# A change to a kernel

A Trainium2 kernel in Tile for eight cores. Each change is traced through the code before it is run; then its result is given, and at the end why.

## The inputs

From the reference program:

~~~python
kernel_name = 'mk_macaron_d1_jaxref_r8_fc11b5'
_drawn_inputs = setup_float32
def setup_float32(seed: int=0):
    np.random.seed(seed)
    _w = jnp.asarray
    def _L0_attn_setup():
        import math
        import jax, jax.numpy as jnp
        import numpy as np
        EMBED_DIM = 128
        NUM_HEADS = 16
        HEAD_DIM = EMBED_DIM // NUM_HEADS
        def _xavier(key, fan_in, fan_out):
            lim = math.sqrt(6.0 / (fan_in + fan_out))
            return jax.random.uniform(key, (fan_out, fan_in), jnp.float32, -lim, lim)
        key = jax.random.key(0)
        kx, kq, kk, kv, ko = jax.random.split(key, 5)
        B, L = (4, 256)
        x = jax.random.normal(kx, (B, L, EMBED_DIM), jnp.float32)
        return {'x': x, 'wq': _xavier(kq, EMBED_DIM, EMBED_DIM), 'bq': jnp.zeros((EMBED_DIM,), jnp.float32), 'wk': _xavier(kk, EMBED_DIM, EMBED_DIM), 'bk': jnp.zeros((EMBED_DIM,), jnp.float32), 'wv': _xavier(kv, EMBED_DIM, EMBED_DIM), 'bv': jnp.zeros((EMBED_DIM,), jnp.float32), 'wo': _xavier(ko, EMBED_DIM, EMBED_DIM), 'bo': jnp.zeros((EMBED_DIM,), jnp.float32)}
    _L0_attn_in = _L0_attn_setup()
    def _L0_ffn_setup():
        import jax, jax.numpy as jnp
        import numpy as np
        EMB = 128
        FF = 4 * EMB
        def _ternary(w):
            scale = jnp.maximum(jnp.mean(jnp.abs(w)), 1e-08)
            w_t = jnp.clip(jnp.round(w / scale), -1.0, 1.0)
            return w + jax.lax.stop_gradient(w_t - w)
        key = jax.random.key(0)
        kx, k1, k2, kb1, kb2 = jax.random.split(key, 5)
        x = jax.random.normal(kx, (4, 256, EMB), dtype=jnp.float32)
        lim1 = 1.0 / np.sqrt(EMB)
        lim2 = 1.0 / np.sqrt(FF)
        W1 = jax.random.uniform(k1, (FF, EMB), jnp.float32, -lim1, lim1)
        b1 = jax.random.uniform(kb1, (FF,), jnp.float32, -lim1, lim1)
        W2 = jax.random.uniform(k2, (EMB, FF), jnp.float32, -lim2, lim2)
        b2 = jax.random.uniform(kb2, (EMB,), jnp.float32, -lim2, lim2)
        return {'x': x, 'W1': W1, 'b1': b1, 'W2': W2, 'b2': b2}
    _L0_ffn_in = _L0_ffn_setup()
    _d = {'L0_attn_x': _L0_attn_in['x'], 'L0_attn_wq': _L0_attn_in['wq'], 'L0_attn_bq': _L0_attn_in['bq'], 'L0_attn_wk': _L0_attn_in['wk'], 'L0_attn_bk': _L0_attn_in['bk'], 'L0_attn_wv': _L0_attn_in['wv'], 'L0_attn_bv': _L0_attn_in['bv'], 'L0_attn_wo': _L0_attn_in['wo'], 'L0_attn_bo': _L0_attn_in['bo'], 'L0_ffn_W1': _L0_ffn_in['W1'], 'L0_ffn_b1': _L0_ffn_in['b1'], 'L0_ffn_W2': _L0_ffn_in['W2'], 'L0_ffn_b2': _L0_ffn_in['b2']}
    _x0 = _d['L0_attn_x']
    _d['L0_attn_x'] = jax.random.normal(jax.random.fold_in(jax.random.key(0), 1), (16, 512, 128), dtype=_x0.dtype)
    del _x0
    return _d
def setup_float32(seed=0):
    import zlib
    import numpy as np
    out = dict(_drawn_inputs(seed))
    spreads = {'L0_attn_bq': (0.0, 0.8),
     'L0_attn_bk': (0.0, 2.0),
     'L0_attn_bv': (0.0, 0.8),
     'L0_attn_bo': (0.0, 2.0)}
    factors = {'L0_attn_wq': 8.0,
     'L0_attn_wk': 8.0,
     'L0_attn_wv': 8.0,
     'L0_attn_wo': 8.0,
     'L0_ffn_b1': 8.0,
     'L0_ffn_b2': 64.0}
    for name, (base, spread) in spreads.items():
        noise = np.random.default_rng([zlib.crc32(name.encode()), seed]).standard_normal(out[name].shape)
        drawn = base * np.exp(spread * noise) if base else spread * noise
        out[name] = jnp.asarray(drawn.astype(out[name].dtype))
    for name, factor in factors.items():
        out[name] = (out[name] * factor).astype(out[name].dtype)
    return out
def setup_inputs():
    return {k: jnp.asarray(v).astype(jnp.bfloat16) for k, v in setup_float32(0).items()}
~~~

## The kernel

This version passes the check below.

~~~python
import concourse.bass as bass
import concourse.tile as tile
from concourse import mybir
from concourse.masks import make_identity
F32 = mybir.dt.float32
F16 = mybir.dt.float16
U32 = mybir.dt.uint32
I32 = mybir.dt.int32
U16 = mybir.dt.uint16
BF16 = mybir.dt.bfloat16
ALU = mybir.AluOpType
ACT = mybir.ActivationFunctionType
AX = mybir.AxisListType
MS = 64.0
SHIFT = 70.0
ZMAX = 1e33
def input_shard_spec():
    return {"L0_attn_x": (("core_a", "core_b", "hbm"), None, None)}
def kernel(tc, ins, outs):
    nc = tc.nc
    x, out = ins["L0_attn_x"], outs[0]
    NB = x.shape[0]
    E = mybir.EngineType
    with (
        tc.tile_pool(name="const", bufs=1) as cp,
        tc.tile_pool(name="work", bufs=2) as wp,
        tc.tile_pool(name="pp", bufs=7) as pp,
        tc.tile_pool(name="psS", bufs=2, space=bass.MemoryType.PSUM) as psS,
        tc.tile_pool(name="psM", bufs=3, space=bass.MemoryType.PSUM) as psM,
        tc.manual_schedule(engines={E.PE, E.Activation, E.DVE, E.Pool}),
    ):
        xin = [cp.tile([128, 4, 128], BF16, name=f"xin{b}") for b in range(NB)]
        xv = [x[b].rearrange("(p c) d -> p c d", c=4) for b in range(NB)]
        w1 = cp.tile([128, 4, 128], BF16, name="w1")
        w2 = cp.tile([128, 512], BF16, name="w2")
        wl = {n: cp.tile([128, 128], BF16, name=n) for n in ("wq", "wk", "wv", "wo")}
        b1b = cp.tile([128, 4], BF16, name="b1b")
        b2b = cp.tile([128, 128], BF16, name="b2b")
        bob = cp.tile([128, 128], BF16, name="bob")
        brow = cp.tile([1, 1, 128], BF16, name="brow")
        bvc = cp.tile([128, 1], BF16, name="bvc")
        nc.scalar.dma_start(out=w1[:], in_=ins["L0_ffn_W1"].rearrange("(p c) d -> p c d", c=4))
        nc.sync.dma_start(out=xin[0][:], in_=xv[0])
        nc.sync.dma_start(out=w2[:], in_=ins["L0_ffn_W2"][:, :])
        nc.scalar.preload_act_table_set("gelu_and_others")
        nc.scalar.dma_start(out=xin[1][:], in_=xv[1])
        nc.sync.dma_start(out=b1b[:], in_=ins["L0_ffn_b1"].rearrange("(p c) -> p c", c=4))
        nc.sync.dma_start(out=b2b[:], in_=ins["L0_ffn_b2"][:].partition_broadcast(128))
        for n in ("wk", "wq", "wv", "wo"):
            nc.sync.dma_start(out=wl[n][:], in_=ins["L0_attn_" + n][:, :])
        nc.sync.dma_start(out=brow[:, 0, :], in_=ins["L0_attn_bq"].rearrange("(o e) -> o e", o=1))
        nc.sync.dma_start(out=bvc[:], in_=ins["L0_attn_bv"].rearrange("(e o) -> e o", o=1))
        nc.sync.dma_start(out=bob[:], in_=ins["L0_attn_bo"][:].partition_broadcast(128))
        wz = cp.tile([128, 512], BF16, name="wz")
        nc.vector.memset(wz[:].bitcast(U32), 0)
        def warm(n, pool=psM):
            pw = pool.tile([128, 512], F32, tag="A" if pool is psM else "S", name="pw")
            for _ in range(n):
                nc.tensor.matmul(out=pw[:], lhsT=wz[:, 0:128], rhs=wz[:], start=True, stop=True)
        idb = cp.tile([128, 128], BF16, name="idb")
        make_identity(nc, idb[:])
        nhalf = cp.tile([128, 4], F32, name="nhalf")
        nc.gpsimd.memset(nhalf[:], -0.5)
        wqk = cp.tile([128, 2, 2, 8, 16], BF16, name="wqk")
        nc.vector.memset(wqk[:].rearrange("p a g j i -> p (a g j i)").bitcast(U32), 0)
        nmax = []
        for i in range(2):
            t = cp.tile([128, 2, 16, 16], BF16, name=f"nmax{i}")
            nc.vector.memset(t[:].rearrange("p a h i -> p (a h i)").bitcast(U32), 0)
            nmax.append(t)
        onesf = cp.tile([128, 128], F32, name="onesf")
        nc.vector.memset(onesf[:], 1.0 / 65536.0)
        c256 = cp.tile([128, 128], BF16, name="c256")
        nc.vector.memset(c256[:], 1.0 / 256.0)
        c128 = cp.tile([128, 128], BF16, name="c128")
        nc.vector.memset(c128[:], 1.0 / 128.0)
        browp = cp.tile([1, 3, 16, 16], F16, name="browp")
        nc.vector.memset(browp[:].rearrange("p a h i -> p (a h i)").bitcast(U32), 0)
        idh = cp.tile([128, 128], F16, name="idh")
        nc.gpsimd.tensor_copy(out=idh[:], in_=idb[:])
        vx = cp.tile([128, NB * 16, 4, 9], F16, name="vx")
        nc.gpsimd.memset(vx[:, :, :, 8:9], 1.0)
        kt = []
        for b in range(NB):
            t = cp.tile([128, 4, 16, 16], F16, name=f"kt{b}")
            nc.gpsimd.memset(t[:].rearrange("p c h i -> p (c h i)").bitcast(U32), 0)
            kt.append(t)
        negm = cp.tile([128, 1], F16, name="negm")
        nc.gpsimd.memset(negm[:], -1.0 / 512.0)
        def stats(st, xs, c):
            nc.vector.bn_stats(out=st[:, c, :], in_=xs[:, c, :])
        def rstd(mv, st, rs, c0, n):
            for c in range(c0, c0 + n):
                nc.vector.bn_aggr(out=mv[:, c, :], in_=st[:, c, :])
            nc.vector.tensor_scalar(out=rs[:, c0 : c0 + n], in0=mv[:, c0 : c0 + n, 1], scalar1=1e-5, scalar2=None, op0=ALU.add)
            nc.gpsimd.tensor_tensor(out=rs[:, c0 : c0 + n], in0=rs[:, c0 : c0 + n], in1=nhalf[:, :n], op=ALU.pow)
        def ln_tiles(n, tag):
            return [wp.tile([128, n, k] if k else [128, n], F32, tag=f"{tag}{nm}", name=nm) for nm, k in (("st", 6), ("mv", 2), ("rs", 0))]
        def ln_stats(xs, n, tag):
            st, mv, rs = ln_tiles(n, tag)
            for c0 in range(0, n, 2):
                stats(st, xs, c0)
                stats(st, xs, c0 + 1)
                rstd(mv, st, rs, c0, 2)
            return mv, rs
        def normalize(xs, n, tag, mv, rs, eng):
            xn = wp.tile([128, n, 128], F16, tag=tag + "xn", name="xn")
            for c in range(n):
                eng.tensor_scalar(out=xn[:, c, :], in0=xs[:, c, :], scalar1=mv[:, c, 0:1], scalar2=rs[:, c : c + 1],
                                  op0=ALU.subtract, op1=ALU.mult)
            return xn
        def turn(xn, n):
            ptt = psM.tile([128, n, 128], F16, tag="A", name="ptt")
            for c in range(n):
                nc.tensor.transpose(ptt[:, c, :], xn[:, c, :], idh[:])
            return ptt
        def ln_apply(xs, n, tag, mv, rs, xT=None):
            ptt = turn(normalize(xs, n, tag, mv, rs, nc.vector), n)
            if xT is None:
                xT = cp.tile([128, n, 128], F16, name=tag + "xT")
            nc.vector.tensor_copy(out=xT[:], in_=ptt[:])
            return xT
        def begin_hidden(n):
            phs = []
            for c0 in (0, 2):
                tile_ = psS.tile([128, 2, 512 if n > 2 else n * 128], F32, tag="S", name="ph")
                ph = tile_[:, :, : n * 128]
                for c in (0, 1) if n > 2 else (slice(0, 2),):
                    chunks = slice(c0, c0 + 2) if n <= 2 else slice(c0 + c, c0 + c + 1)
                    width = 2 if n <= 2 else 1
                    nc.tensor.matmul(out=ph if n <= 2 else ph[:, c : c + 1, :], lhsT=b1T[:],
                                     rhs=idb[0:4, chunks].unsqueeze(2).to_broadcast([4, width, n * 128]), start=True, stop=False)
                phs.append(ph)
            return phs
        def hidden(xT, n, tag, phs=None):
            hs = wp.tile([128, 4, n, 128], F16, tag=tag + "h", name="hs")
            phs = phs or begin_hidden(n)
            for c0 in (0, 2):
                ph = phs[c0 // 2]
                for c in range(2):
                    nc.tensor.matmul(out=ph[:, c, :], lhsT=w1T[:, c0 + c, :], rhs=xT.rearrange("p n t -> p (n t)"), start=False, stop=(c == 1 or n > 2))
                nc.scalar.activation(out=hs[:, c0 : c0 + 2].rearrange("p c n t -> p c (n t)"), in_=ph, func=ACT.Gelu)
                yield hs
        def all_of(gen):
            r = None
            for r in gen:
                pass
            return r
        def project_out(hs, n, py, resid):
            nc.tensor.matmul(out=py[:], lhsT=c256[:], rhs=b2b[:].unsqueeze(1).to_broadcast([128, n, 128]), start=True, stop=False)
            if resid is not None:
                nc.tensor.matmul(out=py[:], lhsT=idb[:], rhs=resid, start=False, stop=False)
            yield
            for c in range(4):
                for t in range(n):
                    nc.tensor.matmul(out=py[:, t, :], lhsT=hs[:, c, t, :], rhs=w2T[:, c, :], start=False, stop=(c == 3 and t == n - 1))
                yield
        wsum = cp.tile([128, 2], F32, name="wsum")
        thr = cp.tile([128, 2], F32, name="thr")
        nthr = cp.tile([128, 2], F32, name="nthr")
        def tern_sum(w, i, name):
            junk = cp.tile([128, 512], BF16, name=name + "j")
            nc.scalar.activation(out=junk[:], in_=w, func=ACT.Abs, accum_out=wsum[:, i : i + 1])
            pm = psM.tile([128, 512], F32, tag="A", name="pm")
            nc.tensor.matmul(out=pm[:, 0:1], lhsT=onesf[:], rhs=wsum[:, i : i + 1], start=True, stop=True)
            return pm
        def tern_cut(w, i, val, name, pm, between=None):
            nc.vector.tensor_scalar(out=thr[:, i : i + 1], in0=pm[:, 0:1], scalar1=1e-8, scalar2=0.5, op0=ALU.max, op1=ALU.mult)
            nc.vector.tensor_scalar(out=nthr[:, i : i + 1], in0=thr[:, i : i + 1], scalar1=-1.0, scalar2=None, op0=ALU.mult)
            pos = cp.tile([128, 512], BF16, name=name + "p")
            nc.vector.tensor_scalar(out=pos[:], in0=w, scalar1=thr[:, i : i + 1], scalar2=val, op0=ALU.is_gt, op1=ALU.mult)
            if between is not None:
                between()
            neg = cp.tile([128, 512], BF16, name=name + "n")
            nc.vector.tensor_scalar(out=neg[:], in0=w, scalar1=nthr[:, i : i + 1], scalar2=val, op0=ALU.is_lt, op1=ALU.mult)
            t = cp.tile([128, 512], BF16, name=name + "t")
            nc.vector.tensor_tensor(out=t[:], in0=pos[:], in1=neg[:], op=ALU.subtract)
            return t
        w1f = w1[:].rearrange("p c d -> p (c d)")
        warm(7)
        mv0, rs0 = ln_stats(xin[0], 4, "l10")
        pm1 = tern_sum(w1f, 0, "t1")
        warm(2)
        pm2 = tern_sum(w2[:], 1, "t2")
        warm(3)
        xn0 = wp.tile([128, 4, 128], F16, tag="l10xn", name="xn")
        nmr = cp.tile([128, 4], F32, name="nmr")
        def apply0(c0):
            nc.vector.scalar_tensor_tensor(out=nmr[:, c0 : c0 + 2], in0=mv0[:, c0 : c0 + 2, 0], scalar=-1.0, in1=rs0[:, c0 : c0 + 2], op0=ALU.mult, op1=ALU.mult)
            for c in range(c0, c0 + 2):
                nc.scalar.activation(out=xn0[:, c, :], in_=xin[0][:, c, :], func=ACT.Identity, scale=rs0[:, c : c + 1], bias=nmr[:, c : c + 1])
        st1, mv1, rs1 = ln_tiles(4, "l11")
        stats(st1, xin[1], 0)
        stats(st1, xin[1], 1)
        apply0(0)
        stats(st1, xin[1], 2)
        stats(st1, xin[1], 3)
        t1 = tern_cut(w1f, 0, 1.0, "t1", pm1, lambda: apply0(2))
        w1T = cp.tile([128, 4, 128], F16, name="w1T")
        pt = psM.tile([128, 4, 128], BF16, tag="A", name="pt1")
        for c in range(4):
            nc.tensor.transpose(pt[:, c, :], t1[:, c * 128 : (c + 1) * 128], idb[:])
        nc.scalar.copy(out=w1T[:], in_=pt[:])
        ptb = psM.tile([4, 128], BF16, tag="A", name="ptb")
        nc.tensor.transpose(ptb[:], b1b[:], idb[:])
        b1T = cp.tile([4, 128], BF16, name="b1T")
        nc.vector.tensor_copy(out=b1T[:], in_=ptb[:])
        ptt = turn(xn0, 4)
        xT1 = [cp.tile([128, 4, 128], F16, name=f"l1{b}xT") for b in range(NB)]
        nc.vector.tensor_copy(out=xT1[0][:], in_=ptt[:])
        rstd(mv1, st1, rs1, 0, 4)
        ids = cp.tile([128, 128], BF16, name="ids")
        nc.gpsimd.tensor_scalar(out=ids[:], in0=idb[:], scalar1=1.0 / MS, scalar2=0.0, op0=ALU.mult, op1=ALU.add)
        one1 = cp.tile([1, 1], F16, name="one1")
        nc.gpsimd.memset(one1[:], 1.0)
        nc.gpsimd.memset(browp[:, 1, :, 8:9], MS)
        nc.gpsimd.memset(browp[:, 2, :, 8:9], -SHIFT / MS)
        nc.gpsimd.tensor_scalar(out=browp[:, 0, :, 0:8], in0=brow[:, 0, :].rearrange("p (h i) -> p h i", h=16),
                                scalar1=0.25, scalar2=0.0, op0=ALU.mult, op1=ALU.add)
        bvb = cp.tile([128, 128], BF16, name="bvb")
        nc.gpsimd.tensor_copy(out=bvb[:], in_=bvc[:].to_broadcast([128, 128]))
        hs0 = all_of(hidden(xT1[0][:], 4, "f"))
        t2 = tern_cut(w2[:], 1, 0.5, "t2", pm2)
        p3 = psM.tile([128, 4, 128], BF16, tag="A", name="pt3")
        for i, n in enumerate(("wq", "wk", "wv", "wo")):
            nc.tensor.transpose(p3[:, i, :], wl[n][:], idb[:])
        py0 = psM.tile([128, 4, 128], F32, tag="po", bufs=1, name="py0")
        out0 = project_out(hs0, 4, py0, xin[0][:])
        next(out0)
        w2T = cp.tile([128, 4, 128], F16, name="w2T")
        pt = psM.tile([128, 4, 128], BF16, tag="A", name="pt2")
        t2v = t2[:].rearrange("d (p c) -> d c p", c=4)
        for c in range(4):
            nc.tensor.transpose(pt[:, c, :], t2v[:, c, :], idb[:])
        xn1 = wp.tile([128, 4, 128], F16, tag="l11xn", name="xn")
        def apply1(c0):
            for c in range(c0, c0 + 2):
                nc.vector.tensor_scalar(out=xn1[:, c, :], in0=xin[1][:, c, :], scalar1=mv1[:, c, 0:1], scalar2=rs1[:, c : c + 1], op0=ALU.subtract, op1=ALU.mult)
        apply1(0)
        nc.vector.tensor_copy(out=w2T[:], in_=pt[:])
        apply1(2)
        next(out0)
        next(out0)
        ptt = turn(xn1, 4)
        nc.vector.tensor_copy(out=xT1[1][:], in_=ptt[:])
        next(out0)
        next(out0)
        hs1 = all_of(hidden(xT1[1][:], 4, "f"))
        pb = psM.tile([128, 512], F32, tag="A", name="pb")
        for i in range(3):
            for g in range(2):
                nc.tensor.matmul(out=pb[:, i * 2 + g : i * 2 + g + 1], lhsT=browp[:, i, g * 8 : g * 8 + 8, :].rearrange("p j i -> p (j i)"),
                                 rhs=one1[:], start=True, stop=True)
        mv, rs = ln_stats(py0, 4, "l20")
        for i in range(2):
            nc.vector.tensor_scalar(
                out=wqk[:, i, :, :, 0:8],
                in0=p3[:, i, :].rearrange("p (g j i) -> p g j i", g=2, j=8),
                scalar1=0.25 if i == 0 else 1.0, scalar2=None, op0=ALU.mult,
            )
        wkvo = cp.tile([128, 3, 128], BF16, name="wkvo")
        nc.vector.tensor_copy(out=wkvo[:], in_=p3[:, 1:4, :])
        bqk = cp.tile([128, 6], F32, name="bqk")
        nc.vector.tensor_copy(out=bqk[:], in_=pb[:, 0:6])
        mask = cp.tile([128, 8], F32, name="mask")
        nc.vector.tensor_reduce(out=mask[:], in_=idb[:].rearrange("p (j i) -> p j i", j=8), axis=AX.X, op=ALU.add)
        nc.scalar.preload_act_table_set("exp_and_others")
        xn = normalize(py0, 4, "l20", mv, rs, nc.vector)
        x1 = [cp.tile([128, 4, 128], F32, name=f"x1_{b}") for b in range(NB)]
        nc.scalar.copy(out=x1[0][:], in_=py0[:])
        py1 = psM.tile([128, 4, 128], F32, tag="A", name="py1")
        all_of(project_out(hs1, 4, py1, xin[1][:]))
        nc.scalar.copy(out=x1[1][:], in_=py1[:])
        kT = [cp.tile([128, 2, 512], F16, name=f"k{b}") for b in range(NB)]
        kBD = cp.tile([128, NB * 16, 512], F16, name="kBD")
        kS = cp.tile([128, NB * 16, 64], F16, name="kS")
        qA = cp.tile([128, NB * 2, 512], F16, name="qA")
        xTs = [cp.tile([128, 4, 128], F16, name=f"xT2{b}") for b in range(NB)]
        xTc = [cp.tile([128, 4, 128], F16, name=f"xTc{b}") for b in range(NB)]
        def center(b, xn, nxh=None):
            pm = psM.tile([128, 512], F32, tag="A", name="pmean")
            for c in range(4):
                nc.tensor.matmul(out=pm[:, 0:1], lhsT=xn[:, c, :], rhs=negm[:], start=(c == 0), stop=(c == 3))
            if nxh is not None:
                nc.vector.tensor_copy(out=nxh[:], in_=pm[:, 0:1])
            nxb = wp.tile([128, 1], F32, tag="nxb", name="nxb")
            nc.vector.tensor_copy(out=nxb[:], in_=pm[:, 0:1])
            return nxb
        def project(b, i, g, on_act):
            dst = (qA[:, 2 * b + g, :], kT[b][:, g, :])[i]
            src = (xTs, xTc)[i][b]
            pq = psM.tile([128, 512], F32, tag="A", name="pq")
            nc.tensor.matmul(out=pq[:], lhsT=wqk[:, i, g].rearrange("p j i -> p (j i)"),
                             rhs=src[:].rearrange("p n t -> p (n t)"), start=True, stop=True)
            bias = bqk[:, i * 2 + g : i * 2 + g + 1]
            if on_act:
                nc.scalar.activation(out=dst, in_=pq[:], func=ACT.Identity, bias=bias)
            else:
                nc.vector.tensor_scalar(out=dst, in0=pq[:], scalar1=bias, scalar2=None, op0=ALU.add)
        def spread(b, h, eng):
            eng.tensor_scalar(out=kBD[:, 16 * b + h, :], in0=kT[b][:, h // 8, :], scalar1=mask[:, h % 8 : h % 8 + 1], scalar2=0.0, op0=ALU.mult, op1=ALU.add)
        def begin_rows(nxh):
            pk = psM.tile([128, 4, 128], F32, tag="A", name="pk")
            nc.tensor.matmul(out=pk[:], lhsT=nxh[:].to_broadcast([128, 128]), rhs=wkvo[:, 0, :].unsqueeze(1).to_broadcast([128, 4, 128]),
                             start=True, stop=False)
            return pk
        def key_rows(b, pk=None):
            src = xTs[b] if pk is not None else xTc[b]
            first = pk is None
            if first:
                pk = psM.tile([128, 4, 128], F32, tag="A", name="pk")
            for c in range(4):
                nc.tensor.matmul(out=pk[:, c, :], lhsT=src[:, c, :], rhs=wkvo[:, 0, :], start=first, stop=first or c == 3)
            return pk[:].rearrange("p c (h i) -> p c h i", h=16)
        def key_squares(b, sq, src, gs, on_act):
            hs_ = slice(8 * gs[0], 8 * gs[-1] + 8)
            if on_act:
                nc.scalar.activation(out=sq[:, :, hs_, :], in_=src[:, :, hs_, :], func=ACT.Square)
                nc.scalar.copy(out=kt[b][:, :, hs_, 0:8], in_=src[:, :, hs_, :])
            else:
                nc.vector.tensor_copy(out=kt[b][:, :, hs_, 0:8], in_=src[:, :, hs_, :])
                nc.gpsimd.tensor_tensor(out=sq[:, :, hs_, :], in0=kt[b][:, :, hs_, 0:8], in1=kt[b][:, :, hs_, 0:8], op=ALU.mult)
        def select(b, sq, gs):
            nh = 8 * len(gs)
            k = kt[b][:, :, 8 * gs[0] : 8 * gs[0] + nh, :]
            n = wp.tile([128, 4, nh], F32, tag=f"n{nh}", name="n")
            nc.vector.tensor_reduce(out=n[:], in_=sq[:, :, 8 * gs[0] : 8 * gs[0] + nh, :], axis=AX.X, op=ALU.add)
            yield
            m = wp.tile([128, 2, nh], U16, tag=f"m{nh}", name="m")
            nc.vector.tensor_tensor(out=m[:], in0=n[:, 2:4], in1=n[:, 0:2], op=ALU.is_gt)
            n2 = wp.tile([128, 2, nh], F32, tag=f"n2{nh}", name="n2")
            nc.vector.tensor_tensor(out=n2[:], in0=n[:, 2:4], in1=n[:, 0:2], op=ALU.max)
            nc.vector.copy_predicated(out=k[:, 0:2, :, 0:8], mask=m[:].unsqueeze(3).to_broadcast([128, 2, nh, 8]), data=k[:, 2:4, :, 0:8])
            yield
            m2 = wp.tile([128, nh], U16, tag=f"m2{nh}", name="m2")
            nc.vector.tensor_tensor(out=m2[:], in0=n2[:, 1], in1=n2[:, 0], op=ALU.is_gt)
            nc.vector.copy_predicated(out=k[:, 0, :, 0:8], mask=m2[:].unsqueeze(2).to_broadcast([128, nh, 8]), data=k[:, 1, :, 0:8])
            yield
            ptt = psM.tile([128, len(gs), 128], F16, tag="A", name="pks")
            for i in range(len(gs)):
                nc.tensor.transpose(ptt[:, i, :], k[:, 0, 8 * i : 8 * i + 8, :].rearrange("p j i -> p (j i)"), idh[:])
            nc.vector.tensor_copy(out=ks[b][:, gs[0] : gs[0] + len(gs), :], in_=ptt[:].rearrange("p g (k o) -> p g k o", o=2)[:, :, :, 0])
            yield
        ks = [cp.tile([128, 2, 64], F16, name=f"ks{b}") for b in range(NB)]
        ready = set()
        def spread_s(b, h, eng):
            ready.add((b, h))
            eng.tensor_scalar(out=kS[:, 16 * b + h, :], in0=ks[b][:, h // 8, :], scalar1=mask[:, h % 8 : h % 8 + 1], scalar2=0.0, op0=ALU.mult, op1=ALU.add)
        def values(b, on_act):
            pv = psM.tile([128, 4, 128], F32, tag="A", name="pv")
            for c in range(4):
                nc.tensor.matmul(out=pv[:, c, :], lhsT=xTs[b][:, c, :], rhs=wkvo[:, 1, :], start=True, stop=True)
            for c in range(4):
                src = pv[:, c].rearrange("p (h i) -> p h i", h=16)
                dst = vx[:, 16 * b : 16 * b + 16, c, 0:8]
                if on_act:
                    nc.scalar.copy(out=dst, in_=src)
                else:
                    nc.vector.tensor_copy(out=dst, in_=src)
        units = [(0, 0, 2), (0, 2, 2), (1, 0, 2), (1, 2, 1), (1, 3, 1)]
        LAST = units[-1]
        items = [(u, tuple(range(h, h + 2 // u[2]))) for u in units for h in range(0, 16, 2 // u[2])]
        qBt, pos_, Ps = {}, {}, {}
        x2 = {u: cp.tile([128, u[2], 128], F32, name=f"x2{i}") for i, u in enumerate(units)}
        xT3t = [cp.tile([128, 4, 128], F16, name=f"xT3{b}") for b in range(NB)]
        xT3 = {(b, c0, n): xT3t[b][:, c0 : c0 + n, :] for b, c0, n in units}
        zmax = cp.tile([128, len(units)], F32, name="zmax")
        def search(u, h, w):
            b, c0, n = u
            nm = nmax[units.index(u) % 2]
            for qc in range(n):
                c = c0 + qc
                pa = psM.tile([128, w, 64], F32, tag="A", name="pa")
                nc.tensor.matmul(out=pa[:], lhsT=qA[:, 2 * b + h // 8, c * 128 : c * 128 + 128], rhs=kS[:, 16 * b + h : 16 * b + h + w, :], start=True, stop=True)
                nc.vector.tensor_reduce(out=nm[:, qc, h : h + w, 8], in_=pa[:], axis=AX.X, op=ALU.max, negate=True)
        def shifted(u, g, heads):
            b, c0, n = u
            nm = nmax[units.index(u) % 2]
            pq = psM.tile([128, n * 128], F32, tag="A", name="pqB")
            for qc in range(n):
                nc.tensor.matmul(out=pq[:, qc * 128 : qc * 128 + 128], lhsT=nm[:, qc, 8 * g : 8 * g + 8, :].rearrange("p j i -> p (j i)"),
                                 rhs=ids[:], start=True, stop=True)
            t = wp.tile([128, n * 128], F16, tag="qB", bufs=4, name="qB")
            nc.vector.scalar_tensor_tensor(out=t[:], in0=pq[:], scalar=bqk[:, 4 + g : 5 + g], in1=qA[:, 2 * b + g, c0 * 128 : (c0 + n) * 128],
                                           op0=ALU.add, op1=ALU.add)
            for h in heads:
                qBt[u, h] = t
        def scores(u, hs_):
            b, c0, n = u
            s = psS.tile([128, len(hs_), 4, n * 128], F32, tag="S", name="s")
            for i, h in enumerate(hs_):
                for kc in range(4):
                    nc.tensor.matmul(out=s[:, i, kc, :], lhsT=kBD[:, 16 * b + h, kc * 128 : kc * 128 + 128], rhs=qBt[u, h][:], start=True, stop=True)
            P = pp.tile([128, len(hs_), 4, n * 128], BF16, tag="P", name="P")
            nc.scalar.activation(out=P[:], in_=s[:], func=ACT.Exp)
            for i, h in enumerate(hs_):
                Ps[u, h] = P[:, i]
        def weigh(u, hs_):
            b, c0, n = u
            if hs_[0] == 0:
                pos_[u] = psM.tile([128, n, 16, 9], F32, tag="po", bufs=1, name="po")
            for h in hs_:
                for qc in range(n):
                    for kc in range(4):
                        nc.tensor.matmul(out=pos_[u][:, qc, h, :], lhsT=Ps[u, h][:, kc, qc * 128 : qc * 128 + 128],
                                         rhs=vx[:, 16 * b + h, kc, :], start=(kc == 0), stop=(kc == 3))
        def finish(u, po, check, lnt=None):
            b, c0, n = u
            i = units.index(u)
            rz = wp.tile([128, n, 16], F32, tag="rz", name="rz")
            nc.vector.reciprocal(out=rz[:], in_=po[:, :, :, 8])
            on = wp.tile([128, n, 16, 8], F16, tag="on", name="on")
            nc.vector.tensor_tensor(out=on[:], in0=po[:, :, :, 0:8], in1=rz[:].unsqueeze(3).to_broadcast([128, n, 16, 8]), op=ALU.mult)
            if check:
                nc.vector.tensor_reduce(out=zmax[:, i : i + 1], in_=po[:, :, :, 8], axis=AX.XY, op=ALU.max)
            yield
            if i < 2:
                yield
            ptt = psM.tile([128, n, 128], F16, tag="A", name="pot")
            for qc in range(n):
                nc.tensor.transpose(ptt[:, qc, :], on[:, qc].rearrange("p h i -> p (h i)"), idh[:])
            oT = wp.tile([128, n, 128], F16, tag="oT", name="oT")
            nc.vector.tensor_copy(out=oT[:], in_=ptt[:])
            yield
            pz = psM.tile([128, n, 128], F32, tag="A", name="pz")
            for qc in range(n):
                nc.tensor.matmul(out=pz[:, qc, :], lhsT=oT[:, qc, :], rhs=wkvo[:, 2, :], start=True, stop=True)
            nc.vector.tensor_tensor(out=x2[u][:], in0=pz[:], in1=x1[b][:, c0 : c0 + n, :], op=ALU.add)
            if lnt is None:
                yield
            st, mv, rs = lnt or ln_tiles(n, "l3")
            for c in range(n):
                stats(st, x2[u], c)
            rstd(mv, st, rs, 0, n)
            yield
            if lnt is None:
                if i < 2:
                    yield
                    yield
                yield
                yield from apply3(u, mv, rs)
        def apply3(u, mv, rs):
            xn = normalize(x2[u], u[2], "l3", mv, rs, nc.vector)
            yield
            ptt = turn(xn, u[2])
            nc.vector.tensor_copy(out=xT3[u], in_=ptt[:])
        def prepare(b, xn):
            ptt = turn(xn, 4)
            nc.vector.tensor_copy(out=xTs[b][:], in_=ptt[:])
            yield
            nxb = center(b, xn)
            yield
            nc.vector.tensor_scalar(out=xTc[b][:], in0=xTs[b][:], scalar1=nxb[:, 0:1], scalar2=None, op0=ALU.add)
            yield
            sq = wp.tile([128, 4, 16, 8], F32, tag="sq", name="sq")
            key_squares(b, sq, key_rows(b), (0, 1), False)
            yield
            project(b, 1, 0, False)
            yield
            later = list(range(16))
            def key():
                if later:
                    spread(b, later.pop(0), nc.gpsimd)
            t = select(b, sq, (0, 1))
            next(t)
            key()
            yield
            project(b, 1, 1, True)
            key()
            yield
            next(t)
            next(t)
            key()
            yield
            key()
            yield
            next(t)
            key()
            yield
            project(b, 0, 0, False)
            for h in range(4):
                spread_s(b, h, nc.gpsimd)
            yield
            for h in range(4, 8):
                spread_s(b, h, nc.gpsimd)
            key()
            yield
            key()
            yield
            project(b, 0, 1, False)
            key()
            yield
            small = list(range(8, 16))
            while small or later:
                for h in small[:2]:
                    spread_s(b, h, nc.gpsimd)
                del small[:2]
                key()
                yield
                if len(later) == 4:
                    values(b, False)
        nm2 = cp.tile([128, 4, 8, 16], BF16, name="nm2")
        nc.gpsimd.memset(nm2[:].rearrange("p c h i -> p (c h i)").bitcast(U32), 0)
        def redo(us, lnt):
            pall = cp.tile([128, NB * 16, 4, 9], F32, name="pall")
            qs = cp.tile([128, 512], F16, name="qs")
            qc_ = cp.tile([128, 512], F16, name="qc_")
            kc_ = cp.tile([128, 512], F16, name="kc_")
            vc = cp.tile([128, 4, 9], F16, name="vc")
            mx = cp.tile([128, 4], BF16, name="mx")
            Pr = cp.tile([128, 4, 512], BF16, name="Pr")
            bs = sorted({u[0] for u in us})
            with tc.For_i(2 * bs[0], 2 * bs[-1] + 2, 1) as bg:
                nc.vector.tensor_copy(out=qc_[:], in_=qA[:, bass.ds(bg, 1), :].rearrange("p o k -> p (o k)"))
                with tc.For_i(0, 8, 1) as j:
                    nc.vector.tensor_copy(out=kc_[:], in_=kBD[:, bass.ds(bg * 8 + j, 1), :].rearrange("p o k -> p (o k)"))
                    for qc in range(4):
                        pa = psM.tile([128, 512], F32, tag="A", name="ra")
                        nc.tensor.matmul(out=pa[:], lhsT=qc_[:, qc * 128 : qc * 128 + 128], rhs=kc_[:], start=True, stop=True)
                        nc.vector.tensor_reduce(out=mx[:, qc : qc + 1], in_=pa[:], axis=AX.X, op=ALU.max, negate=True)
                    nc.vector.tensor_copy(out=nm2[:, :, bass.ds(j, 1), 8], in_=mx[:].unsqueeze(2))
                pq = psM.tile([128, 512], F32, tag="A", name="rqB")
                for qc in range(4):
                    nc.tensor.matmul(out=pq[:, qc * 128 : qc * 128 + 128], lhsT=nm2[:, qc].rearrange("p j i -> p (j i)"),
                                     rhs=ids[:], start=True, stop=True)
                nc.vector.tensor_tensor(out=qs[:], in0=pq[:], in1=qc_[:], op=ALU.add)
                with tc.For_i(0, 8, 1) as j:
                    nc.vector.tensor_copy(out=kc_[:], in_=kBD[:, bass.ds(bg * 8 + j, 1), :].rearrange("p o k -> p (o k)"))
                    nc.vector.tensor_copy(out=vc[:], in_=vx[:, bass.ds(bg * 8 + j, 1), :, :].rearrange("p o c i -> p (o c) i"))
                    for half in range(2):
                        s = psS.tile([128, 2, 512], F32, tag="S", name="rs")
                        for i in range(2):
                            kc = half * 2 + i
                            nc.tensor.matmul(out=s[:, i, :], lhsT=kc_[:, kc * 128 : kc * 128 + 128], rhs=qs[:], start=True, stop=True)
                        nc.scalar.activation(out=Pr[:, half * 2 : half * 2 + 2, :], in_=s[:], func=ACT.Exp)
                    po = psM.tile([128, 4, 9], F32, tag="A", name="rpo")
                    for qc in range(4):
                        for kc in range(4):
                            nc.tensor.matmul(out=po[:, qc, :], lhsT=Pr[:, kc, qc * 128 : qc * 128 + 128], rhs=vc[:, kc, :],
                                             start=(kc == 0), stop=(kc == 3))
                    nc.vector.tensor_copy(out=pall[:, bass.ds(bg * 8 + j, 1), :, :].rearrange("p o c i -> p (o c) i"), in_=po[:])
            for b, c0, n in us:
                all_of(finish((b, c0, n), pall[:, 16 * b : 16 * b + 16, c0 : c0 + n, :].rearrange("p h c i -> p c h i"), False, lnt))
        def flagged(i, n):
            big = wp.tile([128, n], F32, tag=f"big{i}", name="big")
            nc.vector.tensor_scalar(out=big[:], in0=zmax[:, i : i + n], scalar1=ZMAX, scalar2=None, op0=ALU.is_gt)
            yield
            pf = psM.tile([128, 512], F32, tag="A", name="pf")
            nc.tensor.matmul(out=pf[0:1, 0:n], lhsT=one_col[:], rhs=big[:], start=True, stop=True)
            flag = wp.tile([1, 1], I32, tag=f"flag{i}", name="flag")
            nc.vector.tensor_reduce(out=flag[:], in_=pf[0:1, 0:n], axis=AX.X, op=ALU.max)
            flags[i] = flag
            yield
        flags = {}
        def guard(flag, us, table, lnt=None):
            v = nc.values_load(flag[0:1, 0:1], skip_runtime_bounds_check_because="only compared with zero")
            with tc.If(v > 0, preferred_fallthrough_block=False):
                redo(us, lnt)
                nc.scalar.preload_act_table_set(table)
        one_col = cp.tile([128, 1], F32, name="one_col")
        nc.gpsimd.memset(one_col[:], 1.0)
        ptt = turn(xn, 4)
        nxh = cp.tile([128, 1], F16, name="nxh")
        nxb = center(0, xn, nxh)
        pk = begin_rows(nxh)
        warm(1, psS)
        nc.vector.tensor_copy(out=xTs[0][:], in_=ptt[:])
        nc.vector.tensor_scalar(out=xTc[0][:], in0=xTs[0][:], scalar1=nxb[:, 0:1], scalar2=None, op0=ALU.add)
        st, mv, rs = ln_tiles(4, "l21")
        for c in range(4):
            stats(st, x1[1], c)
        sq0 = wp.tile([128, 4, 16, 8], F32, tag="sq", name="sq")
        src = key_rows(0, pk)
        key_squares(0, sq0, src, (0,), True)
        project(0, 0, 0, True)
        project(0, 1, 0, True)
        key_squares(0, sq0, src, (1,), True)
        warm(4, psS)
        sel = select(0, sq0, (0,))
        next(sel)
        next(sel)
        next(sel)
        rstd(mv, st, rs, 0, 4)
        next(sel)
        project(0, 1, 1, True)
        project(0, 0, 1, True)
        for h in range(8):
            spread_s(0, h, nc.vector if h < 4 else nc.gpsimd)
        spread(0, 0, nc.vector)
        spread(0, 1, nc.vector)
        plan = []
        for u, hs_ in [(units[0], range(8, 16))] + [(u, range(g * 8, g * 8 + 8)) for u in units[1:] for g in range(2)]:
            w = 4
            for h in hs_[::w]:
                plan.append((search, (u, h, w), w * u[2] // 2))
            plan.append((shifted, (u, hs_[0] // 8, hs_), 0))
        nxt = 8
        def ahead():
            nonlocal nxt
            fn, args, n = plan.pop(0)
            fn(*args)
            nxt += n
        def target(k):
            return k + 11
        search(units[0], 0, 2)
        values(0, True)
        warm(1, psS)
        shifted(units[0], 0, (0, 1))
        search(units[0], 2, 2)
        for h in range(2, 8):
            spread(0, h, nc.gpsimd)
        xn = wp.tile([128, 4, 128], F16, tag="l21xn", name="xn")
        def apply2(c0):
            for c in range(c0, c0 + 2):
                nc.gpsimd.tensor_scalar(out=xn[:, c, :], in0=x1[1][:, c, :], scalar1=mv[:, c, 0:1], scalar2=rs[:, c : c + 1], op0=ALU.subtract, op1=ALU.mult)
        apply2(0)
        sel = select(0, sq0, (1,))
        def steps(n):
            for _ in range(n):
                next(sel)
        wob = cp.tile([128, 128], F32, name="wob")
        def constant():
            pz = psM.tile([128, 128], F32, tag="A", name="pz")
            nc.tensor.matmul(out=pz[:], lhsT=c128[:], rhs=bob[:], start=True, stop=False)
            nc.tensor.matmul(out=pz[:], lhsT=bvb[:], rhs=wkvo[:, 2, :], start=False, stop=True)
            nc.scalar.copy(out=wob[:], in_=pz[:])
        start = {
            7: [constant],
            0: [lambda: shifted(units[0], 0, (2, 3)), lambda: steps(3)],
            1: [lambda: search(units[0], 4, 4)],
            3: [lambda: steps(1), lambda: shifted(units[0], 0, range(4, 8))],
        }
        background = [prepare(1, xn)]
        ov = out.rearrange("(r b) (p c) d -> b p r c d", b=NB, c=4)
        def mine(b, c0, n, py, us):
            m = cp.tile([128, n, 128], BF16, name=f"mine{b}{c0}")
            for u in us:
                part = slice(u[1] - c0, u[1] - c0 + u[2])
                nc.vector.tensor_tensor(out=m[:, part, :], in0=py[:, part, :], in1=x2[u][:], op=ALU.add)
            return b, c0, n, m
        def send(b, c0, n, m):
            every = cp.tile([128, 8, n * 128], BF16, name=f"every{b}{c0}")
            with tc.collective(replica_groups=[list(range(8))], shared_outs=[every[:]], sems=1) as cc:
                (recv,) = cc.sems
                cc.remote_dma_broadcast_einops(every[:], m[:].rearrange("p n d -> p (n d)"), remote_sem=recv, repeat="R p f -> S p R f")
                cc.wait_inc(recv, 16, acquire=[every[:]])
            nc.sync.dma_start(out=ov[b][:, :, c0 : c0 + n, :], in_=every[:].rearrange("p r (c d) -> p r c d", c=n))
        def second(t):
            f = flagged(0, 2)
            yield
            next(f)
            next(t)
            yield
            next(f)
            for _ in t:
                yield
            guard(flags[0], units[:2], "exp_and_others")
            nc.scalar.preload_act_table_set("gelu_and_others")
            py = psM.tile([128, 4, 128], F32, tag="A", name="py")
            h = hidden(xT3t[0][:], 4, "f")
            o = project_out(next(h), 4, py, None)
            next(h)
            nc.scalar.preload_act_table_set("exp_and_others")
            for _ in range(3):
                next(o)
            yield
            next(o)
            next(o)
            m = mine(0, 0, 4, py, units[:2])
            yield
            yield
            send(*m)
        def third(t):
            f = flagged(2, 2)
            next(f)
            next(t)
            yield
            next(f)
            for _ in t:
                yield
        waiting = []
        hold = 0
        for k, (u, h) in enumerate(items):
            scores(u, h)
            waiting.append((u, h))
            for f in start.get(k, ()):
                f()
            if k == 8:
                for b in range(NB):
                    nc.gpsimd.tensor_tensor(out=x1[b][:], in0=x1[b][:], in1=wob[:].unsqueeze(1).to_broadcast([128, 4, 128]), op=ALU.add)
            if k == 3:
                for h in range(8, 16):
                    spread_s(0, h, nc.vector if h < 12 else nc.gpsimd)
                apply2(2)
                for h in range(8, 16):
                    spread(0, h, nc.gpsimd)
            if k > 3 and plan and nxt <= target(k):
                fn, (u2, h2, w2), n2 = plan[0]
                if fn is shifted or (u2[0], h2 + w2 - 1) in ready:
                    ahead()
            for t in background[:2] if k > 7 else ():
                try:
                    next(t)
                except StopIteration:
                    background.remove(t)
            if hold:
                hold -= 1
                continue
            for _ in range(2):
                if len(waiting) > 2:
                    pu, ph = waiting.pop(0)
                    weigh(pu, ph)
                    if ph[-1] == 15:
                        t = finish(pu, pos_[pu], True)
                        next(t)
                        background.insert(0, second(t) if pu == units[1] else third(t) if pu == units[3] else t)
                        hold = 2
                        break
        for t in background:
            all_of(t)
        nc.scalar.preload_act_table_set("gelu_and_others")
        guard(flags[2], units[2:4], "gelu_and_others")
        phs = begin_hidden(3)
        for pu, ph in waiting:
            weigh(pu, ph)
        hs = all_of(hidden(xT3t[1][:, 0:3, :], 3, "f2", phs))
        lnt = ln_tiles(1, "l4")
        t = finish(LAST, pos_[LAST], True, lnt)
        next(t)
        next(t)
        f = flagged(4, 1)
        next(f)
        next(t)
        next(f)
        py = psM.tile([128, 3, 128], F32, tag="po", bufs=1, name="py")
        all_of(project_out(hs, 3, py, None))
        guard(flags[4], [LAST], "gelu_and_others", lnt)
        phs = begin_hidden(1)
        all_of(apply3(LAST, *lnt[1:]))
        every = cp.tile([128, 8, 2, 128], BF16, name="every12")
        every0 = cp.tile([128, 8, 256], BF16, name="every10")
        with tc.collective(replica_groups=[list(range(8))], shared_outs=[every0[:], every[:]], sems=3) as cc:
            m = mine(1, 0, 2, py[:, 0:2, :], units[2:3])[3]
            cc.remote_dma_broadcast_einops(every0[:], m[:].rearrange("p n d -> p (n d)"), remote_sem=cc.sems[0], repeat="R p f -> S p R f")
            m = mine(1, 2, 1, py[:, 2:3, :], units[3:4])[3]
            cc.remote_dma_broadcast_einops(every[:, :, 0, :], m[:, 0, :], remote_sem=cc.sems[1], repeat="R p f -> S p R f")
            hs = all_of(hidden(xT3[LAST], 1, "f3", phs))
            py = psM.tile([128, 1, 128], F32, tag="A", name="py")
            all_of(project_out(hs, 1, py, None))
            m = mine(1, 3, 1, py, [LAST])[3]
            cc.wait_inc(cc.sems[0], 16, acquire=[every0[:]])
            nc.sync.dma_start(out=ov[1][:, :, 0:2, :], in_=every0[:].rearrange("p r (c d) -> p r c d", c=2))
            cc.remote_dma_broadcast_einops(every[:, :, 1, :], m[:, 0, :], remote_sem=cc.sems[2], repeat="R p f -> S p R f")
            cc.wait_inc(cc.sems[1], 16, acquire=[every[:, :, 0, :]])
            cc.wait_inc(cc.sems[2], 16, acquire=[every[:, :, 1, :]])
        nc.sync.dma_start(out=ov[1][:, :, 2:4, :], in_=every[:])
~~~

## The check

Each version is built for the chip and then run in the instruction-level simulator with its race detector on. The run must end, and the outputs must be finite and agree with the reference within bounds. A version can fail by a data race, a semaphore race, a deadlock, NaN or inf, wrong values, a read of memory that it has not written, or a refusal by the build. The simulator fills memory that was never written with NaN and refuses most reads of bytes that still belong to an earlier tile. Tile gives a tile its slot at its first write; tiles of one tag take their slots in the order in which the code first writes them, while other ready work may be reordered; a deadlock over slots is found when the kernel is built.

## Change 1, to the kernel above

~~~diff
--- before.py
+++ after.py
@@ -121,25 +121,31 @@
             nc.vector.tensor_copy(out=xT[:], in_=ptt[:])
             return xT
         def begin_hidden(n):
-            phs = []
-            for c0 in (0, 2):
-                tile_ = psS.tile([128, 2, 512 if n > 2 else n * 128], F32, tag="S", name="ph")
-                ph = tile_[:, :, : n * 128]
-                for c in (0, 1) if n > 2 else (slice(0, 2),):
-                    chunks = slice(c0, c0 + 2) if n <= 2 else slice(c0 + c, c0 + c + 1)
-                    width = 2 if n <= 2 else 1
-                    nc.tensor.matmul(out=ph if n <= 2 else ph[:, c : c + 1, :], lhsT=b1T[:],
-                                     rhs=idb[0:4, chunks].unsqueeze(2).to_broadcast([4, width, n * 128]), start=True, stop=False)
-                phs.append(ph)
-            return phs
+            return [begin_pair(n, c0) for c0 in (0, 2)]
+        def begin_pair(n, c0):
+            pair = psS.tile([128, 2, 512 if n > 2 else n * 128], F32, tag="S", name="ph")
+            ph = pair[:, :, : n * 128]
+            w = 1 if n > 2 else 2
+            for c in range(0, 2, w):
+                nc.tensor.matmul(out=ph[:, c : c + w, :], lhsT=b1T[:], rhs=idb[0:4, c0 + c : c0 + c + w].unsqueeze(2).to_broadcast([4, w, n * 128]),
+                                 start=True, stop=False)
+            return ph
         def hidden(xT, n, tag, phs=None):
             hs = wp.tile([128, 4, n, 128], F16, tag=tag + "h", name="hs")
-            phs = phs or begin_hidden(n)
             for c0 in (0, 2):
-                ph = phs[c0 // 2]
+                ph = phs[c0 // 2] if phs else begin_pair(n, c0)
                 for c in range(2):
                     nc.tensor.matmul(out=ph[:, c, :], lhsT=w1T[:, c0 + c, :], rhs=xT.rearrange("p n t -> p (n t)"), start=False, stop=(c == 1 or n > 2))
                 nc.scalar.activation(out=hs[:, c0 : c0 + 2].rearrange("p c n t -> p c (n t)"), in_=ph, func=ACT.Gelu)
+                yield hs
+        def hidden_b(xT, n, tag):
+            hs = wp.tile([128, 4, n, 128], F16, tag=tag + "h", name="hs")
+            for c0 in (0, 2):
+                ph = psS.tile([128, 2, n * 128], F32, tag="S", name="ph")
+                for c in range(2):
+                    nc.tensor.matmul(out=ph[:, c, :], lhsT=w1T[:, c0 + c, :], rhs=xT.rearrange("p n t -> p (n t)"), start=True, stop=True)
+                for c in range(2):
+                    nc.scalar.activation(out=hs[:, c0 + c].rearrange("p n t -> p (n t)"), in_=ph[:, c, :], func=ACT.Gelu, bias=b1f[:, c0 + c : c0 + c + 1])
                 yield hs
         def all_of(gen):
             r = None
@@ -183,6 +189,8 @@
         warm(2)
         pm2 = tern_sum(w2[:], 1, "t2")
         warm(3)
+        b1f = cp.tile([128, 4], F32, name="b1f")
+        nc.gpsimd.tensor_copy(out=b1f[:], in_=b1b[:])
         xn0 = wp.tile([128, 4, 128], F16, tag="l10xn", name="xn")
         nmr = cp.tile([128, 4], F32, name="nmr")
         def apply0(c0):
@@ -201,10 +209,6 @@
         for c in range(4):
             nc.tensor.transpose(pt[:, c, :], t1[:, c * 128 : (c + 1) * 128], idb[:])
         nc.scalar.copy(out=w1T[:], in_=pt[:])
-        ptb = psM.tile([4, 128], BF16, tag="A", name="ptb")
-        nc.tensor.transpose(ptb[:], b1b[:], idb[:])
-        b1T = cp.tile([4, 128], BF16, name="b1T")
-        nc.vector.tensor_copy(out=b1T[:], in_=ptb[:])
         ptt = turn(xn0, 4)
         xT1 = [cp.tile([128, 4, 128], F16, name=f"l1{b}xT") for b in range(NB)]
         nc.vector.tensor_copy(out=xT1[0][:], in_=ptt[:])
@@ -219,7 +223,7 @@
                                 scalar1=0.25, scalar2=0.0, op0=ALU.mult, op1=ALU.add)
         bvb = cp.tile([128, 128], BF16, name="bvb")
         nc.gpsimd.tensor_copy(out=bvb[:], in_=bvc[:].to_broadcast([128, 128]))
-        hs0 = all_of(hidden(xT1[0][:], 4, "f"))
+        hs0 = all_of(hidden_b(xT1[0][:], 4, "f"))
         t2 = tern_cut(w2[:], 1, 0.5, "t2", pm2)
         p3 = psM.tile([128, 4, 128], BF16, tag="A", name="pt3")
         for i, n in enumerate(("wq", "wk", "wv", "wo")):
@@ -245,12 +249,15 @@
         nc.vector.tensor_copy(out=xT1[1][:], in_=ptt[:])
         next(out0)
         next(out0)
-        hs1 = all_of(hidden(xT1[1][:], 4, "f"))
+        hs1 = all_of(hidden_b(xT1[1][:], 4, "f"))
         pb = psM.tile([128, 512], F32, tag="A", name="pb")
         for i in range(3):
             for g in range(2):
                 nc.tensor.matmul(out=pb[:, i * 2 + g : i * 2 + g + 1], lhsT=browp[:, i, g * 8 : g * 8 + 8, :].rearrange("p j i -> p (j i)"),
                                  rhs=one1[:], start=True, stop=True)
+        ptb = psM.tile([4, 128], BF16, tag="A", name="ptb")
+        nc.tensor.transpose(ptb[:], b1b[:], idb[:])
+        b1T = cp.tile([4, 128], BF16, name="b1T")
         mv, rs = ln_stats(py0, 4, "l20")
         for i in range(2):
             nc.vector.tensor_scalar(
@@ -264,6 +271,7 @@
         nc.vector.tensor_copy(out=bqk[:], in_=pb[:, 0:6])
         mask = cp.tile([128, 8], F32, name="mask")
         nc.vector.tensor_reduce(out=mask[:], in_=idb[:].rearrange("p (j i) -> p j i", j=8), axis=AX.X, op=ALU.add)
+        nc.vector.tensor_copy(out=b1T[:], in_=ptb[:])
         nc.scalar.preload_act_table_set("exp_and_others")
         xn = normalize(py0, 4, "l20", mv, rs, nc.vector)
         x1 = [cp.tile([128, 4, 128], F32, name=f"x1_{b}") for b in range(NB)]
@@ -407,9 +415,9 @@
         def finish(u, po, check, lnt=None):
             b, c0, n = u
             i = units.index(u)
-            rz = wp.tile([128, n, 16], F32, tag="rz", name="rz")
+            rz = wp.tile([128, n, 16], F32, tag="rz" if lnt is None else "rzl", name="rz")
             nc.vector.reciprocal(out=rz[:], in_=po[:, :, :, 8])
-            on = wp.tile([128, n, 16, 8], F16, tag="on", name="on")
+            on = wp.tile([128, n, 16, 8], F16, tag="on" if lnt is None else "onl", name="on")
             nc.vector.tensor_tensor(out=on[:], in0=po[:, :, :, 0:8], in1=rz[:].unsqueeze(3).to_broadcast([128, n, 16, 8]), op=ALU.mult)
             if check:
                 nc.vector.tensor_reduce(out=zmax[:, i : i + 1], in_=po[:, :, :, 8], axis=AX.XY, op=ALU.max)
@@ -419,7 +427,7 @@
             ptt = psM.tile([128, n, 128], F16, tag="A", name="pot")
             for qc in range(n):
                 nc.tensor.transpose(ptt[:, qc, :], on[:, qc].rearrange("p h i -> p (h i)"), idh[:])
-            oT = wp.tile([128, n, 128], F16, tag="oT", name="oT")
+            oT = wp.tile([128, n, 128], F16, tag="oT" if lnt is None else "oTl", name="oT")
             nc.vector.tensor_copy(out=oT[:], in_=ptt[:])
             yield
             pz = psM.tile([128, n, 128], F32, tag="A", name="pz")
@@ -654,6 +662,7 @@
             next(f)
             for _ in t:
                 yield
+            warm(2)
             guard(flags[0], units[:2], "exp_and_others")
             nc.scalar.preload_act_table_set("gelu_and_others")
             py = psM.tile([128, 4, 128], F32, tag="A", name="py")
@@ -719,14 +728,13 @@
         for t in background:
             all_of(t)
         nc.scalar.preload_act_table_set("gelu_and_others")
-        guard(flags[2], units[2:4], "gelu_and_others")
-        phs = begin_hidden(3)
         for pu, ph in waiting:
             weigh(pu, ph)
-        hs = all_of(hidden(xT3t[1][:, 0:3, :], 3, "f2", phs))
         lnt = ln_tiles(1, "l4")
         t = finish(LAST, pos_[LAST], True, lnt)
         next(t)
+        guard(flags[2], units[2:4], "gelu_and_others")
+        hs = all_of(hidden(xT3t[1][:, 0:3, :], 3, "f2"))
         next(t)
         f = flagged(4, 1)
         next(f)
@@ -736,7 +744,6 @@
         all_of(project_out(hs, 3, py, None))
         guard(flags[4], [LAST], "gelu_and_others", lnt)
         phs = begin_hidden(1)
-        all_of(apply3(LAST, *lnt[1:]))
         every = cp.tile([128, 8, 2, 128], BF16, name="every12")
         every0 = cp.tile([128, 8, 256], BF16, name="every10")
         with tc.collective(replica_groups=[list(range(8))], shared_outs=[every0[:], every[:]], sems=3) as cc:
@@ -744,6 +751,7 @@
             cc.remote_dma_broadcast_einops(every0[:], m[:].rearrange("p n d -> p (n d)"), remote_sem=cc.sems[0], repeat="R p f -> S p R f")
             m = mine(1, 2, 1, py[:, 2:3, :], units[3:4])[3]
             cc.remote_dma_broadcast_einops(every[:, :, 0, :], m[:, 0, :], remote_sem=cc.sems[1], repeat="R p f -> S p R f")
+            all_of(apply3(LAST, *lnt[1:]))
             hs = all_of(hidden(xT3[LAST], 1, "f3", phs))
             py = psM.tile([128, 1, 128], F32, tag="A", name="py")
             all_of(project_out(hs, 1, py, None))
~~~

### Trace

1. Hunks in diff order.
   - `begin_hidden` becomes a list over the new `begin_pair(n, c0)`. `hidden` opens one pair at a time when `phs` is None (psS tag "S"). `hidden_b` is new: no bias matmul, a Gelu per bank with `bias=b1f[...]`.
   - New `b1f` [128,4] F32, written by Pool from `b1b`.
   - `ptb`/`b1T` leave the place after `pt1` (psM tag "A").
   - `hs0` and `hs1` use `hidden_b`. `ptb` is transposed after the `pb` matmuls, and `b1T` is copied after `mask`.
   - `finish` uses tags "rzl", "onl", "oTl" when `lnt` is given (wp, bufs=2).
   - `second` gains `warm(2)` before its guard.
   - Tail: `weigh` and the first step of `finish(LAST)` come before `guard(flags[2])`; `hidden(..., 3, "f2")` follows without `phs`.
   - `apply3(LAST)` moves into the collective, after two broadcasts.

2. `begin_pair`, by hand. For n=4: the tile is [128,2,512] F32, two banks; w=1, c=0,1; out `ph[:, 0:1, :]`, rhs `idb[0:4, c0:c0+1]` broadcast to [4,1,512]. For n=3: the same tile, `ph` is 384 wide, each c still in its own 2 KiB bank. For n=1: the tile is [128,2,128], 1 KiB in one bank; w=2, one matmul over [128,2,128], rhs `idb[0:4, c0:c0+2]`.
   Could a second `start=True` clear bits that the first group needs? The Trainium skill's PSUM page gives the zero region as the whole bank in the written quadrants. With n>2 each bank gets one start; with n=1 the bank gets exactly one. The w1T matmuls then use `start=False` over columns whose bits are set, so they add. The `stop` flags are as before.

3. `hidden_b`. It writes `ph` with `start=True, stop=True` per c, each 512 columns in its own bank. The first Gelu may run while PE writes c=1: different banks, and same-bank pairs are ordered by Tile. Shapes: `hs[:, c0 + c]` is [128,4,128], flattened to [128,512], against `ph[:, c, :]` [128,512].
   Is the bias the right number? `w1` row index is p*4+c, since W1 is read as "(p c) d"; the transpose of chunk c gives w1T[d, c, p], so out partition p holds unit 4p+c. `b1b` is "(p c) -> p c", so `b1f[p, c]` is unit 4p+c. The indices agree. The former route used row c of transposed b1b, the same value. ACTIVATE computes func(scale*in+bias) with a [128,1] pointer operand, so `b1f[:, c0 + c : c0 + c + 1]` is legal, and bf16 to F32 is exact.

4. Who writes `b1f` before the first read? `nc.gpsimd.tensor_copy(out=b1f[:], in_=b1b[:])` precedes `hidden_b` in the code; both operands are in SBUF, legal for Pool. It waits for the `b1b` DMA on the sync queue. Pool's earlier work (memsets, the two pow ops of `ln_stats(xin[0])`) depends on nothing after it, and later Pool work such as `rstd(mv1...)` only waits longer. The sync DMA depends on no Pool result. No cycle.

5. `b1T` defined later: is any read before the definition? `hs0` and `hs1`, the only earlier hidden layers, use `hidden_b`, which does not name `b1T`. The first `begin_pair` call comes from `second` in the item loop, far after `nc.vector.tensor_copy(out=b1T[:], in_=ptb[:])`. Tile orders that read after the copy.

6. Tag "A" slots (three). Around `hs0`: `pm2` stays live until `tern_cut(w2...)`; `pt1`, `ptt`, `p3` pass through the other two slots, one tile fewer than before.
   Around the new `ptb`: `p3` is live until the `wkvo` copy, `pb` until the `bqk` copy. `pt2` was released by the `w2T` copy, and the l11 `ptt` by the `xT1[1]` copy, both earlier on DVE. So `ptb` takes the third slot: p3, pb, ptb, all three full.
   Does the next tile, `py1`, ever get one? Its first write on PE waits for a release. DVE runs `ln_stats(py0)` (py0 complete, Pool's pow ready), `wqk` twice, `wkvo`, `bqk`, `mask`, `b1T`; none reads `py1`. ACT's `x1[0]` copy reads `py0`. A slot frees at `wkvo`, so PE proceeds. The suspicion of a slot deadlock ends there.

7. `warm(2)` in `second`. It allocates an "A" tile `pw` that has no reader and is free after the PE writes. Could the interleaved generators hold all three slots at that point? `prepare`, `select`, `finish`, `flagged` and `search` each consume their "A" tile before yielding: for example `select` transposes into `ptt` and copies it into `ks` before its yield, and `flagged` writes `pf` and reduces it in one step. `py` of `second` comes after. Holders are released by DVE work that precedes in code, so the slot arrives. `wz` was memset at the start.

8. `hidden` in `second`, n=4: each pair opens after the previous Gelu is issued. Two "S" slots: the first pair waits for an older score tile's Exp, and the second for the other one. Those Exps stand earlier on ACT, and no Exp waits for a later PE instruction. `project_out` is a generator; its hs reads begin after the second `next(h)`, so `hs` is whole by then.

9. Tail order. New: `weigh` for the waiting items, `next(t)` of LAST, guard, `hidden`, then `next(t)`. The first `next(t)` writes `rz`, `on`, `zmax[:, 4:5]` from `pos_[LAST]`, which all `weigh` calls have completed. LAST has index 4, so the second `next` goes straight to the transposes.
   `on` now lives across `tc.If`. Could `redo(units[2:4], None)` overwrite it? The redo's `finish` has `lnt` None and uses "on", "rz", "oT"; LAST holds "onl" and "rzl". The two families share no slot. `lnt` tiles are first written in `finish`'s third step, after the guard.
   The later `guard(flags[4], [LAST], ..., lnt)` uses the second slots of "rzl", "onl", "oTl"; by then the first ones are consumed (`on` by the transpose, `oT` by the wo matmul).

10. Does `hidden` on `xT3t[1][:, 0:3, :]` still follow the correction? `guard(flags[2], units[2:4], ...)` stands before it and rewrites `xT3` and `x2` of units 2 and 3 when taken. `flags[2]` is set by `third`, in the item loop. `zmax[:, 4]` is outside the columns 2:4 that it read. The gelu set is preloaded before, and again inside the guard after the Exps; there is no ACT instruction between from the moved lines.
    PSUM inside the If: "rs" takes "S" slots, freed since every Exp of the main loop precedes; "ra", "rqB", "rpo" take "A". The old order had no `phs` there either, and none is held now.

11. `py` with tag "po": `pos_[LAST]`'s last reader is the `zmax` reduction in the first `next(t)`, before the guard, so the slot is free for `py`.

12. Moved `apply3`. `lnt[1:]` is mv, rs; `x2[LAST]` is written by the third `next(t)` or the guard. DVE now runs two `mine` ops, then `normalize`; PE runs the turn after `begin_hidden(1)`; the copy writes `xT3t[1][:, 3:4, :]`, and the next line's `hidden(xT3[LAST], 1, "f3", phs)` reads it. "S" holds both `phs`; "A" is otherwise idle for `ptt`, then `py`. The broadcasts read separate `m` tiles (`mine10`, `mine12`), untouched by `apply3`. Semaphore indices, waits of 16 and `acquire` lists are unchanged, with one broadcast per semaphore.

13. SBUF growth: `b1f` 16 bytes, "rzl" 2x64, "onl" 2x256, "oTl" 2x256, about 1.2 KiB before padding. The tiles that dominate (`kBD` 32 KiB, `pp` 14 KiB, the gather tiles) leave the sum far from the limit.

14. Weighing. No step ended in a fault. The riskiest new access is `on` of LAST held over the conditional redo; `tag="on" if lnt is None else "onl"` closes it. Next is the full set of "A" slots at `ptb`, closed by the `wkvo` copy that needs nothing from `py1`. The forecast is that the version passes.

Verdict before the run: it passes the check (chance of passing: 88 in 100).

### Result

The version passed the check.

## Why change 1 passed

A near version deadlocked:

~~~text
concourse.bass_interp.DeadlockException: Deadlock detected!
Tile on_2283 (needed by I-2188, BassTileConditionalBlock from kernel.py::565) is waiting for a slot of tag 'on' (without tag= or offset=, a tile's tag is its name) of pool 'work' (bufs=2); only 1 of that tag's slots is held (by on_2178), but this control-flow block can't start until as many are free as its body uses.
If the tiles on a line above must be live at the same time, raise bufs= for their tag or give some of them another tag.
Core 0, ins I-2336, InstMatmult from kernel.py::130 deadlocked waiting for instruction I-2188, BassTileConditionalBlock from kernel.py::565 to start in instruction I-2336
[cut]
~~~

From that version to this one:

~~~diff
--- before.py
+++ after.py
@@ -416,7 +416,7 @@
             b, c0, n = u
             i = units.index(u)
-            rz = wp.tile([128, n, 16], F32, tag="rz", name="rz")
+            rz = wp.tile([128, n, 16], F32, tag="rz" if lnt is None else "rzl", name="rz")
             nc.vector.reciprocal(out=rz[:], in_=po[:, :, :, 8])
-            on = wp.tile([128, n, 16, 8], F16, tag="on", name="on")
+            on = wp.tile([128, n, 16, 8], F16, tag="on" if lnt is None else "onl", name="on")
             nc.vector.tensor_tensor(out=on[:], in0=po[:, :, :, 0:8], in1=rz[:].unsqueeze(3).to_broadcast([128, n, 16, 8]), op=ALU.mult)
             if check:
@@ -428,5 +428,5 @@
             for qc in range(n):
                 nc.tensor.transpose(ptt[:, qc, :], on[:, qc].rearrange("p h i -> p (h i)"), idh[:])
-            oT = wp.tile([128, n, 128], F16, tag="oT", name="oT")
+            oT = wp.tile([128, n, 128], F16, tag="oT" if lnt is None else "oTl", name="oT")
             nc.vector.tensor_copy(out=oT[:], in_=ptt[:])
             yield
~~~

The easiest place to break is the new tail order. The first `next(t)` of `finish(LAST, ...)` now writes `on` before `guard(flags[2], units[2:4], "gelu_and_others")`, while the transpose that last reads it comes in the second `next(t)`, after the guard.

The guard's `redo` calls `finish` for two units with `lnt` None, so its body uses both of the two "on" slots of pool `work` (bufs=2). The rule comes from the message: a control-flow block "can't start until as many are free as its body uses". In the near version LAST's tile (likely `on_2178`) held one "on" slot, and only a later instruction could free it, while later code waits for the block. That is a cycle, found at build time. Under `tc.manual_schedule` the block keeps its place ahead of that transpose on PE, and it is scheduled as one discrete unit, which makes the wait unavoidable here.

`tag="on" if lnt is None else "onl"` takes LAST's tile out of that tag, so both slots can be free. The "rz" and "oT" renames are not what breaks the cycle: LAST's `rz` has its last read before the guard, and its `oT` is first written after it.

The original kernel was protected by order: its guard stood before `finish(LAST, ...)`. The later `guard(flags[4], [LAST], ...)` needs one "onl" slot, after the first tile's transpose.

On a chip. No chip run of this version is shown, and a pass in the simulator leaves that open.

The trace in hindsight. Step 9 decided it: it saw that LAST's `on` lives across the `tc.If` and that "The two families share no slot". Its question was whether `redo` could overwrite the tile; the near run shows that the danger is a wait for two free slots, which the same line removes.

Step 13 gave no total: its "far from the limit" rested on a few large tiles; its listed growth recounts to 1168 bytes, and the build accepted the space. The pass also settles step 6's doubt over the three "A" slots at `ptb`, and step 7's over `warm(2)`. Whether the guard's arm ran is not shown.

To carry over. When an instruction that writes a pooled tile is moved ahead of a conditional block and its last reader stays behind, count the slots of that tag that the block's body uses against those left free.
